# Output-projection bias moved out of the matmul group and into a DRAM copy of x that is built during attention

A Trainium2 kernel in raw Bass, reviewed for correctness before it was run.

## The reference

~~~python
import numpy as np
import jax
import jax.numpy as jnp
def _softmax(x, axis=-1):
    return jax.nn.softmax(x, axis=axis)
def _gelu(x):
    return jax.nn.gelu(x, approximate=True)
def _silu(x):
    return jax.nn.silu(x)
def _sigmoid(x):
    return jax.nn.sigmoid(x)
def _layernorm(x, axis=-1, eps=1e-05):
    m = jnp.mean(x, axis=axis, keepdims=True)
    v = jnp.var(x, axis=axis, keepdims=True)
    return (x - m) / jnp.sqrt(v + eps)
def _scatter_add(tgt, idx, src, axis=0):
    return tgt.at[idx].add(src)
def _segment_sum(src, seg, n):
    return jax.ops.segment_sum(src, seg, n)
kernel_name = 'mk_xattn_ffn_d1_seqx_r2_27e98e'
def setup_inputs(seed: int=0):
    np.random.seed(seed)
    _w = jnp.asarray
    def _rec_inputs():
        import jax
        import jax.numpy as jnp
        _rk = jax.random.key(seed)
        x = 7.22e-05 + 1 * jax.random.normal(jax.random.fold_in(_rk, 1), (1, 4096, 512), jnp.float32)
        _lenS = 4096 - jax.random.randint(jax.random.fold_in(_rk, 7), (1,), 0, max(1, 4096 // 4) + 1, jnp.int32)
        _lenS2 = 3202 - jax.random.randint(jax.random.fold_in(_rk, 8), (1,), 0, max(1, 3202 // 4) + 1, jnp.int32)
        _ctx_1024P = jax.random.normal(jax.random.fold_in(_rk, 11), (1, 16, 512), jnp.float32)
        _ctx_1024c = jax.random.dirichlet(jax.random.fold_in(_rk, 511), 0.3 * jnp.ones((16,), jnp.float32), (1, 3202))
        _ctx_1024t = jnp.einsum('bsk,bkd->bsd', _ctx_1024c, _ctx_1024P)
        _ctx_1024t = _ctx_1024t * jax.lax.rsqrt(jnp.mean(jnp.square(_ctx_1024t)) + 1e-12) * 0.953939
        ctx_1024 = 4.13588e-05 + 0.999923 * (_ctx_1024t + 0.3 * jax.random.normal(jax.random.fold_in(_rk, 611), (1, 3202, 512), jnp.float32))
        return (x, ctx_1024)
    x, ctx_1024 = _rec_inputs()
    def _L0_xattn_setup():
        import jax, jax.numpy as jnp
        import numpy as np
        from math import sqrt
        D_MODEL = 512
        OUT_D = 512
        N_HEADS = 16
        D_HEAD = D_MODEL // N_HEADS
        def _xavier(key, fan_in, fan_out):
            limit = sqrt(6.0 / (fan_in + fan_out))
            return jax.random.uniform(key, (fan_in, fan_out), jnp.float32, -limit, limit)
        key = jax.random.key(seed)
        ks = jax.random.split(key, 7)
        B, L = (4, 1024)
        queries = jax.random.normal(ks[0], (B, L, D_MODEL), jnp.float32)
        keys = jax.random.normal(ks[1], (B, L, D_MODEL), jnp.float32)
        values = jax.random.normal(ks[2], (B, L, D_MODEL), jnp.float32)
        Wq = _xavier(ks[3], D_MODEL, N_HEADS * D_HEAD)
        Wk = _xavier(ks[4], D_MODEL, N_HEADS * D_HEAD)
        Wv = _xavier(ks[5], D_MODEL, N_HEADS * D_HEAD)
        Wo = _xavier(ks[6], N_HEADS * D_HEAD, OUT_D)
        bq = jnp.zeros((N_HEADS * D_HEAD,), jnp.float32)
        bk = jnp.zeros((N_HEADS * D_HEAD,), jnp.float32)
        bv = jnp.zeros((N_HEADS * D_HEAD,), jnp.float32)
        bo = jnp.zeros((OUT_D,), jnp.float32)
        return {'queries': queries, 'keys': keys, 'values': values, 'Wq': Wq, 'bq': bq, 'Wk': Wk, 'bk': bk, 'Wv': Wv, 'bv': bv, 'Wo': Wo, 'bo': bo}
    _L0_xattn_all = _L0_xattn_setup()
    _L0_xattn_in = {k: v for k, v in _L0_xattn_all.items() if k in ('Wq', 'bq', 'Wk', 'bk', 'Wv', 'bv', 'Wo', 'bo')}
    del _L0_xattn_all
    def _L0_ffn_setup():
        import jax, jax.numpy as jnp
        import numpy as np
        IN_F = 512
        OUT_F = 512
        N_EXPERTS = 8
        TOP_K = 2
        key = jax.random.key(seed)
        ks = jax.random.split(key, 5)
        scale_in = 1.0 / np.sqrt(IN_F)
        x = jax.random.normal(ks[0], (4, 1024, IN_F), dtype=jnp.float32)
        W_experts = jax.random.uniform(ks[1], (N_EXPERTS, OUT_F, IN_F), jnp.float32, -scale_in, scale_in)
        b_experts = jax.random.uniform(ks[2], (N_EXPERTS, OUT_F), jnp.float32, -scale_in, scale_in)
        W_router = jax.random.uniform(ks[3], (N_EXPERTS, IN_F), jnp.float32, -scale_in, scale_in)
        b_router = jax.random.uniform(ks[4], (N_EXPERTS,), jnp.float32, -scale_in, scale_in)
        return {'x': x, 'W_experts': W_experts, 'b_experts': b_experts, 'W_router': W_router, 'b_router': b_router}
    _L0_ffn_all = _L0_ffn_setup()
    _L0_ffn_in = {k: v for k, v in _L0_ffn_all.items() if k in ('W_experts', 'b_experts', 'W_router', 'b_router')}
    del _L0_ffn_all
    return {'x': x, 'ctx_1024': ctx_1024, 'L0_xattn_Wq': _L0_xattn_in['Wq'], 'L0_xattn_bq': _L0_xattn_in['bq'], 'L0_xattn_Wk': _L0_xattn_in['Wk'], 'L0_xattn_bk': _L0_xattn_in['bk'], 'L0_xattn_Wv': _L0_xattn_in['Wv'], 'L0_xattn_bv': _L0_xattn_in['bv'], 'L0_xattn_Wo': _L0_xattn_in['Wo'], 'L0_xattn_bo': _L0_xattn_in['bo'], 'L0_ffn_W_experts': _L0_ffn_in['W_experts'], 'L0_ffn_b_experts': _L0_ffn_in['b_experts'], 'L0_ffn_W_router': _L0_ffn_in['W_router'], 'L0_ffn_b_router': _L0_ffn_in['b_router']}
def reference(x, ctx_1024, L0_xattn_Wq, L0_xattn_bq, L0_xattn_Wk, L0_xattn_bk, L0_xattn_Wv, L0_xattn_bv, L0_xattn_Wo, L0_xattn_bo, L0_ffn_W_experts, L0_ffn_b_experts, L0_ffn_W_router, L0_ffn_b_router):
    import jax
    import jax.numpy as jnp
    def _L0_xattn_ref(queries, keys, values, Wq, bq, Wk, bk, Wv, bv, Wo, bo):
        import jax, jax.numpy as jnp
        import numpy as np
        from math import sqrt
        D_MODEL = 512
        OUT_D = 512
        N_HEADS = 16
        D_HEAD = D_MODEL // N_HEADS
        def _xavier(key, fan_in, fan_out):
            limit = sqrt(6.0 / (fan_in + fan_out))
            return jax.random.uniform(key, (fan_in, fan_out), jnp.float32, -limit, limit)
        B, L, _ = queries.shape
        _, S, _ = keys.shape
        H, E = (N_HEADS, D_HEAD)
        q = (queries @ Wq + bq).reshape(B, L, H, E)
        k = (keys @ Wk + bk).reshape(B, S, H, E)
        v = (values @ Wv + bv).reshape(B, S, H, E)
        scale = 1.0 / sqrt(E)
        scores = jnp.einsum('blhe,bshe->bhls', q, k)
        A = jax.nn.softmax(scale * scores, axis=-1)
        out = jnp.einsum('bhls,bshd->blhd', A, v)
        out = out.transpose(0, 2, 1, 3).reshape(B, L, H * E)
        return out @ Wo + bo
    def _L0_ffn_ref(x, W_experts, b_experts, W_router, b_router):
        import jax, jax.numpy as jnp
        import numpy as np
        IN_F = 512
        OUT_F = 512
        N_EXPERTS = 8
        TOP_K = 2
        router_logits = jnp.einsum('bsd,ed->bse', x, W_router) + b_router
        router_weights = jax.nn.softmax(router_logits, axis=-1)
        if TOP_K < N_EXPERTS:
            topk_w, topk_idx = jax.lax.top_k(router_weights, TOP_K)
            sparse = jnp.zeros_like(router_weights)
            router_weights = jnp.take_along_axis(sparse, topk_idx, axis=-1)
            router_weights = sparse.at[..., :].set(0.0)
            b_idx = jnp.arange(sparse.shape[0])[:, None, None]
            s_idx = jnp.arange(sparse.shape[1])[None, :, None]
            router_weights = sparse.at[b_idx, s_idx, topk_idx].set(topk_w)
        expert_out = jnp.einsum('bsd,eod->bseo', x, W_experts) + b_experts
        return jnp.einsum('bseo,bse->bso', expert_out, router_weights)
    x = x + _L0_xattn_ref(_layernorm(x, axis=-1), ctx_1024, ctx_1024, L0_xattn_Wq, L0_xattn_bq, L0_xattn_Wk, L0_xattn_bk, L0_xattn_Wv, L0_xattn_bv, L0_xattn_Wo, L0_xattn_bo)
    x = x + _L0_ffn_ref(_layernorm(x, axis=-1), L0_ffn_W_experts, L0_ffn_b_experts, L0_ffn_W_router, L0_ffn_b_router)
    return x
_drawn_inputs = setup_inputs
def setup_inputs(seed=0):
    import zlib
    import numpy as np
    out = dict(_drawn_inputs(seed))
    spreads = {'L0_xattn_bq': (0.0, 0.287),
     'L0_xattn_bk': (0.0, 0.8),
     'L0_xattn_bv': (0.0, 0.1),
     'L0_xattn_bo': (0.0, 0.1)}
    factors = {'L0_ffn_b_experts': 8.0}
    for name, (base, spread) in spreads.items():
        noise = np.random.default_rng([zlib.crc32(name.encode()), seed]).standard_normal(out[name].shape)
        drawn = base * np.exp(spread * noise) if base else spread * noise
        out[name] = jnp.asarray(drawn.astype(out[name].dtype))
    for name, factor in factors.items():
        out[name] = (out[name] * factor).astype(out[name].dtype)
    return out
~~~

## The kernel before

This version passed the check below.

Parts that the change does not touch are left out, as marked.

~~~python
from contextlib import ExitStack
import concourse.bass as bass
from concourse import mybir
F32 = mybir.dt.float32
F32R = mybir.dt.float32r
U32 = mybir.dt.uint32
ROW = 516
RSTD_AT, SHIFT_AT, MIX_AT = 512, 513, 514
I32 = mybir.dt.int32
ALU = mybir.AluOpType
ACT = mybir.ActivationFunctionType
AX = mybir.AxisListType
ds = bass.ds
P = 128
CH = 512
EPS = 1e-5
HEADS, DH = 16, 32
HG = P // DH
WIDEST = 30.0
SLACK = 1.02
P_RING = 9
FIRST_BANK, SETS, ATTENDED_BANK = 7, (0, 3), 6
REST_TILE, SUM_TILE = 2, 5
PILED = (4, 9, 14, 19)
REST_V_AT, REST_AT = 13, 21
INVERT_AT, NORMALISE_AT = 7, 12
WO_AFTER, REST_AFTER = 3, 5
FILL_FROM, FILL_ITS = 9, 8
REST_V_TILE, BO_TILE = 16, 8
FIRST_HIGH_TILE, FIRST_LOW_AT = 20, 15
AHEAD_TILES = 2
SHIFT_PART = 2
TERMS = ((0, 0), (0, 1), (1, 0))
PIECE_ENDS = (1, 4, 7, 10, 13, 16, 19, 22)
def build_program(nc, x, ctxT, Wq, bq, Wk, bk, Wv, bv, Wo, bo, WeT, be, WrT, br, out):
    L, D = x.shape
    S = ctxT.shape[1]
    KT = D // P
    NG = HEADS // HG
    NC = L // CH
    NSC = -(-S // CH)
    NT = -(-S // P)
    SP_ = NT * P
    LAST = S - (NT - 1) * P
    NE = br.shape[0]
    SCALE = float(DH) ** -0.5
    TPC = CH // P
    def dram(name, shape, dt):
        return nc.dram_tensor(name, shape, dt, kind="Internal").ap()
    kh_d = dram("kh_scratch", [P, NG, SP_], F32)
    kl_d = dram("kl_scratch", [P, NG, SP_], F32)
    v_d = dram("v_scratch", [P, NT, D], F32)
    qh_d = dram("qh_scratch", [P, NG, L], F32)
    ql_d = dram("ql_scratch", [P, NG, L], F32)
    shift_d = dram("shift_scratch", [HG, NG, L], F32)
    o_d = dram("o_scratch", [HEADS, P, KT, 2 * P], F32)
    table = dram("token_rows", [L, 2 * ROW], F32)
    ctx = ExitStack()
    with ctx:
        def sb(name, shape, dt, where=None):
            return (where or ctx).enter_context(nc.sbuf_tensor(name, shape, dt))
        def sem(name):
            return ctx.enter_context(nc.semaphore(name))
        psum = ctx.enter_context(nc.psum_tensor("psum", [P, 8, CH], F32))
# ... lines 65 to 68 left out
        q_st = [until_slots.enter_context(nc.sbuf_tensor("q_st0", [P, HG, CH], F32R, side="right"))]
        q_in = [sem(f"q_in{b}") for b in range(2)]
        projections(nc, ExitStack(), sb, sem, psum, ident, ident_ready, unbounded, locals())
        wo = sb("wo", [P, 2, NG, D], F32R)
        wo_hi, wo_lo = wo[:, 0], wo[:, 1]
        wr = sb("wr", [P, KT, NE], F32)
        bo_pair = sb("bo_pair", [P, D + P], F32R)
        br_all = sb("br_all", [P, NE], F32)
        small_in = sem("small_in")
        wo_in = sem("wo_in")
        rest_in = sem("rest_in")
        wo_hi_ready = sem("wo_hi_ready")
        wo_lo_ready = sem("wo_lo_ready")
        bo_high_ready = sem("bo_high_ready")
        o_stored = sem("o_stored")
        shared_rows = sb("shared_rows", [P, 4, CH], F32)
        last = last_results(sb, sem, dram, shared_rows, o_d, o_stored)
        q_st.append(until_slots.enter_context(nc.sbuf_tensor("q_st1", [P, HG, CH], F32R, side="right")))
        o_in = [sem(f"o_in{b}") for b in range(2)]
        attended_high = sem("attended_high")
# ... lines 89 to 93 left out
def projections(nc, mem, sb0, sem, psum, ident, ident_ready, unbounded, g):
    L, D, S, KT, NG, NC, NSC, NT, LAST, TPC = (g[n] for n in "L D S KT NG NC NSC NT LAST TPC".split())
    x, ctxT, kh_d, kl_d, v_d, qh_d, ql_d, SCALE = (g[n] for n in "x ctxT kh_d kl_d v_d qh_d ql_d SCALE".split())
    last_w = S - (NSC - 1) * CH
    with mem:
        def sb(name, shape, dt):
            return sb0(name, shape, dt, mem)
        w_raw = [sb(f"w_raw_{n}", [P, KT, D], F32) for n in "kvq"]
# ... lines 102 to 175 left out
        K_SUM_BANK, Q_SUM_BANK = 0, 3
        LN_STEPS = TPC + 5
# ... lines 178 to 187 left out
        with nc.Block() as block:
            @block.sync
            def _(sp):
                def load_ctx(c, b, w):
                    sp.dma_start(raw[b][:, :, 0:w], ctx_v[:, :, ds(c * CH, w)]).then_inc(c_in[b], 16)
                def load_x(c, b):
                    for s in range(places):
                        sp.dma_start(xn[b][:, s * per_place:(s + 1) * per_place, :],
                                     x_v[:, ds(c * places + s, 1), :, :].rearrange("p s u d -> p (s u) d")).then_inc(x_in[b], 16)
                for k in range(KT):
                    sp.dma_start(w_raw[0][:, k, :], g["Wk"][k * P:(k + 1) * P, :]).then_inc(first_in[k], 16)
# ... lines 199 to 201 left out
                sp.dma_start(bq_col[:], g["bq"]).then_inc(bias_in, 16)
                sp.dma_start(bv_all[:], g["bv"].rearrange("(o n) -> o n", o=1).to_broadcast([P, D])).then_inc(bias_in, 16)
                load_ctx(1, 1, CH)
                sp.dma_start(w_raw[2][:], g["Wq"].rearrange("(k p) n -> p k n", p=P)).then_inc(w_in[2], 16)
# ... lines 206 to 469 left out
            def _(pe):
                def products(bank, m, n, lhs, rhs):
# ... lines 472 to 474 left out
                    return mm
                def sum_squares(c, bank, w, squared, summed):
                    pe.wait_ge(squared, (c + 1) * NG)
                    for j in range(NG):
# ... lines 479 to 558 left out
                pe.transpose(psum[0:1, K_SUM_BANK, 0:P], norms[:], ident[:]).then_inc(norms_turned, 1)
def last_results(sb, sem, dram, shared_rows, o_d, o_stored):
    recip, o_sb = shared_rows[:, 0, :], [shared_rows[:, 1 + b, :] for b in range(2)]
    spread = sb("spread", [P, CH // DH], F32)
# ... lines 563 to 586 left out
def split_attended_high(act, g, i):
    act.wait_ge(g["o_in"][i // 2 % 2], 16 * (i // 4 + 1))
    if i >= 2:
        act.wait_ge(g["wo_mm"], i - 1)
    act.activation(attended_parts(g["q_st"], i)[0], attended(g["q_st"], i // 2)[:, :, i % 2, :].bitcast(F32), ACT.Copy).then_inc(g["attended_high"], 1)
def split_attended_low(dve, g, i):
    hi, lo = attended_parts(g["q_st"], i)
    dve.wait_ge(g["attended_high"], i + 1)
    dve.tensor_tensor(lo, attended(g["q_st"], i // 2)[:, :, i % 2, :].bitcast(F32), hi.bitcast(F32), ALU.subtract).then_inc(g["attended_low"], 1)
def project_rows(pe, psum, g, i, bank):
    hi, lo = attended_parts(g["q_st"], i)
    NG, wo_hi, wo_lo = g["NG"], g["wo_hi"], g["wo_lo"]
    pe.wait_ge(g["attended_low"], i + 1)
    terms = [(j, A, W) for j in range(NG) for A, W in ((hi, wo_hi), (hi, wo_lo), (lo, wo_hi))]
    bo, picks = g["bo_pair"][:, 0:g["D"]], g["bo_pair"][:, g["D"]:]
    pe.matmul(psum[:, bank, :], picks, bo, start=True, stop=False)
    for t, (j, A, W) in enumerate(terms):
        mm = pe.matmul(psum[:, bank, :], A[:, j, :], W[:, j, :], start=False, stop=t == len(terms) - 1)
    mm.then_inc(g["wo_mm"], 1)
def store_result(eng, a, j, c):
    place = a["o_d"].rearrange("n (a d) k r -> n d a k r", d=DH)
    b, k = c % 2, c // 2
    for h in range(HG):
        eng.dma_start(place[ds(j * HG + h, 1), :, 2 * b:2 * b + 2, ds(k, 1), :].rearrange("o d a x r -> (o d) a (x r)"),
# ... lines 611 to 616 left out
def broadcast_inverses(pool, a, it):
# ... lines 618 to 620 left out
    for h in range(HG):
        pool.dma_start(a["recip"][h * DH:(h + 1) * DH, :], a["inv_d"][h:h + 1, :].to_broadcast([DH, CH])).then_inc(a["inv_in"], 16)
def invert_sums(dve, a, it):
    dve.wait_ge(a["sums_spread"], it * 16 + 16)
# ... lines 625 to 630 left out
def attention(nc, mem, sb0, sem, psum, unbounded, g):
    S, SP_, NG, NC, NT, LAST, SCALE, D, L = (g[n] for n in "S SP_ NG NC NT LAST SCALE D L".split())
    kh_d, kl_d, v_d, qh_d, ql_d, shift_d = (g[n] for n in "kh_d kl_d v_d qh_d ql_d shift_d".split())
    NIT = NG * NC
    NT = NT - 1
    REST = HG * LAST
    REST_ROWS = 2 * DH + REST
    STEPS = NT + 1
    FILLS = 7 + HG
    ident = g["ident"]
    O_BANK, LAST_SUM_BANK = ATTENDED_BANK, FIRST_BANK
    results = g["last"]
    TPC = CH // P
    STORES = HG * 16
    with mem:
        def sb(name, shape, dt):
            return sb0(name, shape, dt, mem)
        k_st = sb("k_st", [P, 2, S], F32R)
        q_st = g["q_st"]
        shift_ones = sb("shift_ones", [P, P], F32R)
        v_st = sb("v_st", [P, NT, P], F32)
        ones = sb("ones", [P, DH], F32)
        bo_raw = sb("bo_raw", [P, D], F32)
        rest_k_raw = sb("rest_k_raw", [P, NG, 2, LAST], F32)
        rest_k = sb("rest_k", [P, NG, 2, 3 * DH], F32R)
        rest_shift = sb("rest_shift", [P, 3 * DH], F32R)
        rest_v = sb("rest_v", [REST_ROWS, NG, P], F32R)
        rest_raw = sb("rest_raw", [REST_ROWS, NG, P], F32)
        rest_probs = sb("rest_probs", [REST_ROWS, CH], F32)
# ... lines 660 to 668 left out
        neg = sb("neg", [P, HG, TPC], F32R)
        cuts = [0, *PIECE_ENDS, NT]
        pieces = [(a, b - a) for a, b in zip(cuts, cuts[1:])]
        K_PIECES = len(pieces)
        piece_of = {a: n for n, (a, _) in enumerate(pieces)}
        filled = sem("filled")
        picks_filled = sem("picks_filled")
        rest_v_stage = sem("rest_v_stage")
        rest_high = sem("rest_high")
        rest_ready = sem("rest_ready")
        rest_k_in = sem("rest_k_in")
        rest_k_built = sem("rest_k_built")
        ma_k_in = sem("ma_k_in")
# ... lines 682 to 695 left out
        exp_done = sem("exp_done")
        pv_done = sem("pv_done")
        added = sem("added")
        sums_ready, sums_copied, o_final, o_left = (results[n] for n in "sums_ready sums_copied o_final o_left".split())
        small_in, wo_in, wo_hi_ready, wo_lo_ready, o_stored = (
            g[n] for n in "small_in wo_in wo_hi_ready wo_lo_ready o_stored".split())
        wo_hi, wo_lo, wr, bo_pair, br_all = (g[n] for n in "wo_hi wo_lo wr bo_pair br_all".split())
        bo_high_ready, rest_in = g["bo_high_ready"], g["rest_in"]
        def load_k(sp, j, first, n, count):
            for part, src in enumerate((kh_d, kl_d)):
                sp.dma_start(k_st[:, part:part + 1, first:first + n].bitcast(F32), src[:, ds(j, 1), first:first + n]).then_inc(count, 16)
        assert LAST == 2
        def place(t):
            return t + (t >= REST_TILE)
        def fills_before(it, t):
            return it * (STEPS + 1) + place(t) + (t >= SUM_TILE)
        def bank(it, t, h):
            return SETS[fills_before(it, t) % 2] + h - 1 if h else FIRST_BANK
        def rest_bank(it):
# ... lines 715 to 735 left out
        def queries_in(it, shifted):
            per = 48 if shifted else 32
            return per * (it // 2 + 1) - (16 if shifted and it % 2 == 0 else 0)
        with nc.Block() as block:
            @block.gpsimd
            def _(pool):
                pool.memset(bo_pair[:, D:].bitcast(F32), 0.0).then_inc(picks_filled, 1)
                pool.wait_ge(picks_filled, 1)
                for r in (0, DH):
                    pool.memset(bo_pair[r:r + 1, D:].bitcast(F32), 1.0).then_inc(picks_filled, 1)
                pool.wait_ge(picks_filled, 3)
                def split_rest(it):
                    pool.wait_ge(exp_done, it * STEPS + REST_TILE + 1)
                    if it > 0:
                        pool.wait_ge(pv_done, (it - 1) * NT + REST_AT + 1)
                    pool.tensor_copy(rest_split[:], rest_probs[:]).then_inc(rest_high, 1)
                    pool.wait_ge(rest_high, it + 1)
                    pool.tensor_tensor(rest_split[DH:DH + REST, :], rest_probs[DH:DH + REST, :],
                                       rest_split[DH:DH + REST, :].bitcast(F32), ALU.subtract).then_inc(rest_ready, 1)
                    pool.wait_ge(rest_ready, it + 1)
                def pile_first(it):
# ... lines 757 to 762 left out
                    for h in range(HG):
                        rows = slice(h * LAST, (h + 1) * LAST)
                        pool.dma_start(out=pile[rows, h, :], in_=rest_probs[rows, :], accum_op=ALU.add).then_inc(piled, 16)
                def pile_up(it, i):
                    t = PILED[i]
                    pool.wait_ge(exp_done, it * STEPS + place(t) + 1)
                    pool.wait_ge(piled, tile_piled(it, i - 1) if i > 1 else rests_piled(it))
                    pool.dma_start(out=pile[:], in_=probs[:, p_slot(it, t)], accum_op=ALU.add).then_inc(piled, 16)
                for it in range(NIT):
                    split_rest(it)
# ... lines 773 to 776 left out
                    if it == 0:
                        pool.wait_ge(wo_in, 16)
                        pool.tensor_copy(wo_hi, wo_raw[:]).then_inc(wo_hi_ready, 1)
                    if it > 0:
                        broadcast_inverses(pool, results, it - 1)
                    pile_up(it, 2)
                    pile_up(it, 3)
                    if it == 0:
                        pool.wait_ge(wo_hi_ready, 1)
                        pool.tensor_tensor(wo_lo, wo_raw[:], wo_hi.bitcast(F32), ALU.subtract).then_inc(wo_lo_ready, 1)
                    if it == 2:
                        pool.wait_ge(bo_high_ready, 1)
                        pool.tensor_tensor(bo_pair[DH:2 * DH, 0:D], bo_raw[DH:2 * DH, :], bo_pair[DH:2 * DH, 0:D].bitcast(F32), ALU.subtract).then_inc(wo_lo_ready, 1)
                        pool.wait_ge(wo_lo_ready, 2)
            @block.sync
            def _(sp):
                def queries(it, b, shifted):
                    load_queries(sp, g, b, it, q_in[b])
                    if shifted:
                        load_shift(sp, g, b, it, q_in[b])
# ... lines 797 to 812 left out
                def fill_table(i):
                    rows = slice(i * L // FILL_ITS, (i + 1) * L // FILL_ITS)
                    sp.dma_start(g["table"][rows, ROW:ROW + D], g["x"][rows, :]).then_inc(g["table_filled"], 16)
                    sp.dma_start(g["table"][rows, ROW + D:2 * ROW], g["x"][rows, 0:ROW - D]).then_inc(g["table_filled"], 16)
                def step(it, shifted):
                    j, c = divmod(it, NC)
                    reload = c == NC - 1 and j + 1 < NG
                    if reload:
                        for n in range(K_PIECES - 1):
                            keys(j + 1, it, n, shifted)
                            values(j + 1, it, n)
                    if it > 0:
                        result(it - 1)
                    if FILL_FROM <= it < FILL_FROM + FILL_ITS:
                        fill_table(it - FILL_FROM)
                    if reload:
                        keys(j + 1, it, K_PIECES - 1, shifted)
                    if it + 2 < NIT:
                        sp.wait_ge(s_ready, (it + 1) * STEPS)
                        queries(it + 2, it % 2, shifted)
                    if reload:
                        values(j + 1, it, K_PIECES - 1)
                def weighted(shifted):
# ... lines 836 to 838 left out
                    for n in range(2, K_PIECES):
# ... lines 840 to 843 left out
                        if n == REST_AFTER:
                            sp.wait_ge(filled, FILLS)
                            for o in (0, DH, 2 * DH):
                                for h in range(HG):
                                    sp.dma_start(rest_raw[o + h * LAST:o + (h + 1) * LAST, :, h * DH:(h + 1) * DH],
                                                 v_d[0:LAST, NT, :].rearrange("p (j x) -> p j x", j=NG)[:, :, h * DH:(h + 1) * DH]).then_inc(rest_in, 16)
                    queries(1, 1, shifted)
                    sp.dma_start(wr[:], g["WrT"].rearrange("(k p) e -> p k e", p=P)).then_inc(small_in, 16)
                    sp.dma_start(bo_raw[:], g["bo"].rearrange("(o n) -> o n", o=1).to_broadcast(list(bo_raw.shape))).then_inc(small_in, 16)
                    sp.dma_start(br_all[:], g["br"].rearrange("(o n) -> o n", o=1).to_broadcast(list(br_all.shape))).then_inc(small_in, 16)
                    for it in range(NIT - 1):
                        step(it, shifted)
                    sp.wait_ge(s_ready, (NIT - 1) * STEPS)
                    load_attended(sp, g, 0)
                    step(NIT - 1, shifted)
# ... lines 859 to 864 left out
                with sp.If(sp.value_load(unbounded[0:1, 0:1], min_val=0, max_val=1) == 1):
# ... lines 866 to 868 left out
                    with sp.Fori(0, NG) as j:
                        sp.wait_ge(ma_mm, j * (NC * TPC * HG * 2))
                        load_k(sp, j, 0, S, ma_k_in)
                        with sp.Fori(0, NC) as c:
# ... lines 873 to 875 left out
                            for h in range(HG):
                                sp.dma_start(shift_d[h, ds(j, 1), ds(c * CH, CH)].rearrange("o (t p) -> p (o t)", p=P),
                                             neg[:, h, :].bitcast(F32), allow_slow_non_contiguous=True).then_inc(ma_stored, 16)
                    sp.wait_ge(ma_stored, NIT * HG * 16)
                    sp.wait_ge(filled, FILLS)
# ... lines 881 to 883 left out
                with sp.Else():
                    weighted(False)
                sp.wait_ge(s_ready, NIT * STEPS)
                load_attended(sp, g, 1)
                sp.wait_ge(o_stored, (NIT - 1) * STORES)
                sp.wait_ge(g["table_filled"], 32 * FILL_ITS)
            @block.scalar
            def _(act):
                act.preload_act_table(ACT.Exp)
                def fetch(it):
                    act.wait_ge(pv_done, (it + 1) * NT)
                    if it > 1:
                        act.wait_ge(o_stored, (it - 1) * STORES)
                    act.activation(o_sb[it % 2], psum[:, O_BANK, :], ACT.Copy).then_inc(o_left, 1)
                def copy_sums(it):
                    act.wait_ge(sums_ready, it + 1)
                    if it > 0:
                        act.wait_ge(o_final, it)
                    act.activation(recip, psum[:, sum_bank(it), :], ACT.Copy).then_inc(sums_copied, 1)
                def rest(it):
                    act.wait_ge(s_ready, it * STEPS + REST_TILE + 1)
# ... lines 905 to 908 left out
                def step(it):
                    for t in range(NT):
# ... lines 911 to 915 left out
                            copy_sums(it - 1)
                        if t == FIRST_HIGH_TILE and it == NIT - 1:
                            split_attended_high(act, g, 0)
                        if it == 0 and t == REST_V_TILE:
                            act.wait_ge(rest_in, 16 * 3 * HG)
                            act.activation(rest_v[:], rest_raw[:], ACT.Copy).then_inc(rest_v_stage, 1)
                        if it == 1 and t == BO_TILE:
                            act.wait_ge(small_in, 48)
                            act.activation(bo_pair[:, 0:D], bo_raw[:], ACT.Copy).then_inc(bo_high_ready, 1)
                        act.wait_ge(s_ready, it * STEPS + place(t) + 1)
                        if it * NT + t >= P_RING:
                            was, u = divmod(it * NT + t - P_RING, NT)
                            act.wait_ge(pv_done, was * NT + u + 1)
                            if u in PILED:
                                act.wait_ge(piled, tile_piled(was, PILED.index(u)))
# ... lines 931 to 933 left out
                        act.activation(probs[:, p, 0, :], psum[:, FIRST_BANK, :], ACT.Exp, bias=-WIDEST, scale=SCALE).then_inc(first_done, 1)
                        act.activation(probs[:, p, 1:HG, :], psum[:, bank(it, t, 1):bank(it, t, 1) + HG - 1, :], ACT.Exp, bias=-WIDEST, scale=SCALE).then_inc(exp_done, 1)
                for it in range(NIT):
                    step(it)
# ... lines 938 to 940 left out
            def _(dve):
# ... lines 942 to 971 left out
                def build_rest_keys():
                    dve.wait_ge(rest_k_in, 32)
                    for h in range(HG):
                        dve.tensor_copy(rest_places(h), rest_k_raw[h * DH:(h + 1) * DH].rearrange("p j a x -> p (j a) x").unsqueeze(2)
                                        .to_broadcast([DH, NG * 2, 3, LAST])).then_inc(rest_k_built, 1)
                def add(it, k):
                    t = summed[k + 2]
# ... lines 979 to 988 left out
                def merge(it):
# ... lines 990 to 992 left out
                    dve.wait_ge(added, it * adds + tile_adds + 1)
                    dve.wait_ge(piled, tile_piled(it, len(PILED) - 1))
                    nc.vector.tensor_tensor(total[:], total[:], pile[:], ALU.add).then_inc(added, 1)
                def step(it):
                    for k in range(tile_adds):
                        if k == REST_V_AT and it == 0:
                            dve.wait_ge(rest_v_stage, 1)
                            dve.tensor_tensor(rest_v[2 * DH:], rest_raw[2 * DH:], rest_v[2 * DH:].bitcast(F32), ALU.subtract).then_inc(rest_v_stage, 1)
                        add(it, k)
                        if it > 0:
# ... lines 1003 to 1010 left out
                for it in range(NIT):
                    if it == 1:
                        dve.wait_ge(wo_lo_ready, 1)
                    step(it)
                split_attended_low(dve, g, 1)
            @block.tensor
            def _(pe):
# ... lines 1018 to 1053 left out
                def weigh_rest(it):
# ... lines 1055 to 1057 left out
                    nc.tensor.matmul(psum[:, O_BANK, :], rest_v[:, it // NC, :], rest_split[:], start=False, stop=False)
                def over_keys(bank, lhs, rhs, start, stop):
                    for h in range(HG):
                        mm = nc.tensor.matmul(psum[h * DH:(h + 1) * DH, bank, :], lhs(h), rhs(h), start=start, stop=stop)
# ... lines 1062 to 1074 left out
                def sum_probs(it):
                    pe.wait_ge(added, (it + 1) * adds)
                    over_keys(sum_bank(it), lambda h: ones[:], lambda h: even_sums[it % 2][:, h, :], True, True).then_inc(sums_ready, 1)
                def ahead(it, t, shifted):
                    if t >= NT:
# ... lines 1080 to 1119 left out
                    pe.wait_ge(filled, FILLS)
                    for it in range(NIT):
                        step(it, True)
                with pe.Else():
                    for it in range(NIT):
                        step(it, False)
                pe.wait_ge(wo_lo_ready, 2)
                pe.wait_ge(exp_done, NIT * STEPS)
                project_rows(pe, psum, g, 0, 0)
                sum_probs(NIT - 1)
def routed_experts(nc, sb, sem, psum, ident, g):
    L, D, KT, NE = (g[n] for n in "L D KT NE".split())
    NTL = L // P
    K = 2
    NS = (L + NE * (P - 1)) // P
# ... lines 1135 to 1149 left out
    shared = locals()
    with g["until_slots"]:
        route_tokens(nc, ExitStack(), sb, sem, psum, ident, g, shared)
    mix_experts(nc, ExitStack(), sb, sem, psum, ident, g, shared)
def route_tokens(nc, mem, sb0, sem, psum, ident, g, h):
    D, KT, NG, NE = (g[n] for n in "D KT NG NE".split())
    x, WeT, wr, br_all = (g[n] for n in "x WeT wr br_all".split())
    small_in, results, psum_sums = g["small_in"], g["last"], psum[:, 7, :]
    LAST = (HEADS // HG) * (g["L"] // CH) - 1
    STORES = HG * 16
    NTL, K, table, we_hi, we_lo, picked, before, mix = (h[n] for n in "NTL K table we_hi we_lo picked before mix".split())
    lane, number, own, rows_stored = (h[n] for n in "lane number own rows_stored".split())
    mix_ready, mix_stored = h["mix_ready"], h["mix_stored"]
    G4 = 4
    NGR = NTL // G4
    TURN = 2
    ROUTE, SHARE, SCALE, CHOOSE, COUNT, EXPS, WEIGHTS = 6, 7, 5, 8, 10, 10, 11
    STEPS = (NGR - 1) * G4 + WEIGHTS + 1
    WO_BANKS, T_BANK, PART_BANK, R_BANK = 4, 4, 6, 7
    RING = 3
    def root_step(q):
        return (q + 1) * G4 + (q == NGR - 1)
    with mem:
        def sb(name, shape, dt):
            return sb0(name, shape, dt, mem)
        we_raw = [sb(f"we_raw{b}", [P, D], F32) for b in range(RING)]
# ... lines 1176 to 1221 left out
        def split_low(eng, n, done):
            k, e = piece(n)
            eng.wait_ge(we_hi_ready, n + 1)
            eng.tensor_tensor(we_lo[:, k, e, :], we_raw[n % RING][:], we_hi[:, k, e, :].bitcast(F32), ALU.subtract).then_inc(done, 1)
        with nc.Block() as block:
            @block.sync
            def _(sp):
                def load_x(i):
                    sp.dma_start(xb[i % RING][:], x[i * P:(i + 1) * P, :]).then_inc(x_in[i % RING], 16)
                def store_rows(q):
                    sp.wait_ge(rows_ready, q + 1)
                    sp.dma_start(table[q * G4 * P:(q + 1) * G4 * P, 0:MIX_AT].rearrange("(u p) c -> p u c", p=P),
                                 rows[q % 2][:, :, 0:MIX_AT]).then_inc(rows_stored[q % 2], 16)
                def store_mix(q):
                    sp.wait_ge(mix_ready, q + 1)
# ... lines 1237 to 1252 left out
            def _(pool):
                def load_piece(n):
                    k, e = piece(n)
                    if n >= RING:
                        lo_of_piece(pool, n - RING)
                    pool.dma_start(we_raw[n % RING][:], WeT[k * P:(k + 1) * P, e * D:(e + 1) * D]).then_inc(we_in[n % RING], 16)
                for n in range(RING):
                    load_piece(n)
                pool.iota(number[:], [[1, NE]], base=0, channel_multiplier=0, allow_small_or_imprecise_dtypes=True).then_inc(counted, 1)
                pool.iota(h["lane_wide"][:], [[1, P + 1]], base=0, channel_multiplier=0, allow_small_or_imprecise_dtypes=True).then_inc(counted, 1)
                pool.iota(own[:], [[1, 1]], base=0, channel_multiplier=1, allow_small_or_imprecise_dtypes=True).then_inc(counted, 1)
                for i in range(2, NTL + 1, 2):
                    split_low(pool, i - 1, we_lo_pool)
# ... lines 1266 to 1269 left out
            def _(act):
                def split_high(n):
                    k, e = piece(n)
                    act.wait_ge(we_in[n % RING], 16 * (n // RING + 1))
                    act.activation(we_hi[:, k, e, :], we_raw[n % RING][:], ACT.Copy).then_inc(we_hi_ready, 1)
                def root(q):
                    act.wait_ge(var_ready, q + 1)
# ... lines 1277 to 1279 left out
                def copy_turned(i):
# ... lines 1281 to 1284 left out
                    act.activation(turned_rows[:, :, u * P:(u + 1) * P], psum[:, T_BANK + i % 2, :].rearrange("p (k n) -> p k n", k=KT),
                                   ACT.Copy).then_inc(copied, 1)
                def copy_parts(q):
                    act.wait_ge(parted, q + 1)
                    if q:
                        act.wait_ge(routed, 1 + q)
                    act.activation(parts[:], psum[:, PART_BANK, :], ACT.Copy).then_inc(parts_copied, 1)
                def exps(q):
                    act.wait_ge(below_ready, q + 1)
# ... lines 1294 to 1322 left out
            def _(dve):
# ... lines 1324 to 1328 left out
                def residual(i):
                    q, u = divmod(i, G4)
                    dve.wait_ge(wo_mm, i + 1)
                    dve.wait_ge(x_in[i % RING], 16 * (i // RING + 1))
                    if u == 0 and q >= 2:
                        dve.wait_ge(rows_stored[q % 2], 16 * (q // 2))
                    row = rows[q % 2][:, u, 0:D]
                    dve.tensor_tensor(row, psum[:, i % WO_BANKS, :], xb[i % RING][:], ALU.add).then_inc(y_done, 1)
                    dve.wait_ge(y_done, i + 1)
                    n[0] += 1
# ... lines 1339 to 1355 left out
                def choose(q):
# ... lines 1357 to 1369 left out
                    dve.wait_ge(chain, n[0])
                    dve.tensor_tensor(below[:], top[:], top[:, :, 0:1].to_broadcast([P, G4, 8]), ALU.subtract).then_inc(below_ready, 1)
                def count(q):
                    for u in range(G4):
# ... lines 1374 to 1384 left out
                    step(dve.tensor_reduce(total[:], below[:], AX.X, ALU.add))
                    step(dve.reciprocal(total[:], total[:]))
                    dve.tensor_tensor(mix[:, q * G4:(q + 1) * G4, :], below[:, :, 0:K], total[:].unsqueeze(2).to_broadcast([P, G4, K]),
                                      ALU.mult).then_inc(mix_ready, 1)
                def beside(i):
                    if i == 0:
                        dve.wait_ge(small_in, 48)
                        step(dve.memset(wr_wide[:], 0.0))
                        dve.tensor_copy(wr_wide[:, :, 0:NE], wr[:]).then_inc(router_ready, 1)
                        dve.memset(all_one, 1.0).then_inc(router_ready, 1)
                    if i == 1:
                        for b in range(2):
                            step(dve.memset(rows[b][:, :, D:ROW], 0.0))
# ... lines 1398 to 1435 left out
            def _(pe):
# ... lines 1437 to 1458 left out
                    pe.wait_ge(parts_copied, q + 1)
                    if q:
                        pe.wait_ge(below_ready, q)
                    for u in range(G4):
                        mm = pe.matmul(psum[:, R_BANK, u * NE:(u + 1) * NE], parts[:, u * P:(u + 1) * P], fold[:], start=True, stop=True)
                    mm.then_inc(routed, 1)
                pe.wait_ge(small_in, 48)
                for i in range(STEPS):
                    if 0 < i < NTL:
                        project(i)
                    if i == 2:
                        pe.wait_ge(router_ready, 2)
                        pe.wait_ge(results["o_final"], LAST + 1)
# ... lines 1472 to 1480 left out
def mix_experts(nc, mem, sb0, sem, psum, ident, g, h):
# ... lines 1482 to 1486 left out
    NGR = NTL // G4
    HOLD, RES = 6, 3
    AHEAD = 2
    MARKS_OVER = 3
    FAR_FIRST = 2
    RANK_BANK, COUNT_BANK, PLACE_BANK, T_BANK = 0, 1, 2, 4
    OUT_BANKS = (6, 7, 0, 1)
    SKIPPED = float(1 << 20)
    halves = table.rearrange("n (s c) -> (n s) c", s=2)
    NT2 = K * NS
    NSE = NS + NS % 2
    with mem:
        def sb(name, shape, dt):
            return sb0(name, shape, dt, mem)
        be_all = sb("be_all", [P, NE, D], F32)
# ... lines 1502 to 1550 left out
        with nc.Block(no_gpsimd_drain=True) as block:
            @block.sync
            def _(sp):
                for e in range(NE):
                    sp.dma_start(be_all[:, e, :], g["be"][e:e + 1, :].to_broadcast([P, D])).then_inc(be_in, 16)
                sp.wait_ge(be_in, 16 * NE)
            @block.gpsimd
            def _(pool):
                def gather(s):
# ... lines 1560 to 1568 left out
                    if k == 0 or n < HOLD:
                        pool.indirect_dma_start(out=hold[s % HOLD][:, 0:ROW], out_offset=None, in_=halves[:, :],
                                                in_offset=bass.IndirectOffsetOnAxis(ap=near[k][:, n:n + 1], axis=0),
                                                bounds_check=2 * L - 1, oob_is_err=False).then_inc(near_in[s % HOLD], 16)
                    else:
                        pool.indirect_dma_start(out=hold[s % HOLD][:, :], out_offset=None, in_=table[:, :],
                                                in_offset=bass.IndirectOffsetOnAxis(ap=whole[:, n:n + 1], axis=0),
                                                bounds_check=L - 1, oob_is_err=False).then_inc(near_in[s % HOLD], 16)
                def scatter(s):
                    k, n = kn(s)
                    pool.wait_ge(final_done, s + 1)
                    if k == 0:
                        pool.indirect_dma_start(out=halves[:, :], out_offset=bass.IndirectOffsetOnAxis(ap=far[0][:, n:n + 1], axis=0),
                                                in_=res[s % RES], in_offset=None,
                                                bounds_check=2 * L - 1, oob_is_err=False).then_inc(scattered[s % RES], 16)
                    else:
                        pool.indirect_dma_start(out=out[:, :], out_offset=bass.IndirectOffsetOnAxis(ap=whole[:, n:n + 1], axis=0),
                                                in_=res[s % RES][:, 0:D], in_offset=None,
                                                bounds_check=L - 1, oob_is_err=False).then_inc(scattered[s % RES], 16)
                pool.iota(token[:], [[P, NTL]], base=1, channel_multiplier=1, allow_small_or_imprecise_dtypes=True).then_inc(counted, 1)
                for s in range(HOLD):
                    gather(s)
                def gather_far(n):
                    pool.indirect_dma_start(out=hold[(NS + n) % HOLD][:, ROW:2 * ROW], out_offset=None, in_=halves[:, :],
                                            in_offset=bass.IndirectOffsetOnAxis(ap=far[1][:, n:n + 1], axis=0),
                                            bounds_check=2 * L - 1, oob_is_err=False).then_inc(far_in[n], 16)
                for s in range(NT2):
                    scatter(s)
# ... lines 1597 to 1784 left out
_DRAM = ["x", "ctxT", "Wq", "bq", "Wk", "bk", "Wv", "bv", "Wo", "bo", "WeT", "be", "WrT", "br"]
def kernel(x, ctx_1024, L0_xattn_Wq, L0_xattn_bq, L0_xattn_Wk, L0_xattn_bk, L0_xattn_Wv, L0_xattn_bv,
# ... lines 1787 to 1801 left out
    for name, a in zip(_DRAM, laid_out):
        a = np.ascontiguousarray(a)
        arrays[f"in_{name}"] = a
        aps.append(nc.dram_tensor(f"in_{name}", a.shape, mybir.dt.from_np(a.dtype), kind="ExternalInput").ap())
    out = nc.dram_tensor("out", x.shape, F32, kind="ExternalOutput").ap()
# ... lines 1807 to 1810 left out
~~~

## The change

The output-projection bias `bo` no longer enters through an extra high/low matmul at the head of every `project_rows` group. Instead, during attention's later iterations, the sync engine copies x in eight slabs of 512 rows into the scratch `xb_d`, and GpSimd adds a broadcast `bo` to each slab with an accumulating DMA. `route_tokens` then loads its residual rows from `xb_d` instead of `x`. This saves one matmul per projected tile, the `bo_pair` and `bo_raw` buffers, and the engine work that split the bias.

~~~diff
--- before.py
+++ after.py
@@ -25,9 +25,10 @@
 REST_V_AT, REST_AT = 13, 21
 INVERT_AT, NORMALISE_AT = 7, 12
 WO_AFTER, REST_AFTER = 3, 5
 FILL_FROM, FILL_ITS = 9, 8
-REST_V_TILE, BO_TILE = 16, 8
+BIAS_FROM, BIAS_ITS = 19, 8
+REST_V_TILE = 16
 FIRST_HIGH_TILE, FIRST_LOW_AT = 20, 15
 AHEAD_TILES = 2
 SHIFT_PART = 2
 TERMS = ((0, 0), (0, 1), (1, 0))
@@ -53,8 +54,9 @@
     qh_d = dram("qh_scratch", [P, NG, L], F32)
     ql_d = dram("ql_scratch", [P, NG, L], F32)
     shift_d = dram("shift_scratch", [HG, NG, L], F32)
     o_d = dram("o_scratch", [HEADS, P, KT, 2 * P], F32)
+    xb_d = dram("biased_rows", [L, D], F32)
     table = dram("token_rows", [L, 2 * ROW], F32)
     ctx = ExitStack()
     with ctx:
         def sb(name, shape, dt, where=None):
@@ -71,16 +73,16 @@
         projections(nc, ExitStack(), sb, sem, psum, ident, ident_ready, unbounded, locals())
         wo = sb("wo", [P, 2, NG, D], F32R)
         wo_hi, wo_lo = wo[:, 0], wo[:, 1]
         wr = sb("wr", [P, KT, NE], F32)
-        bo_pair = sb("bo_pair", [P, D + P], F32R)
         br_all = sb("br_all", [P, NE], F32)
         small_in = sem("small_in")
         wo_in = sem("wo_in")
         rest_in = sem("rest_in")
         wo_hi_ready = sem("wo_hi_ready")
         wo_lo_ready = sem("wo_lo_ready")
-        bo_high_ready = sem("bo_high_ready")
+        x_copied = sem("x_copied")
+        x_biased = sem("x_biased")
         o_stored = sem("o_stored")
         shared_rows = sb("shared_rows", [P, 4, CH], F32)
         last = last_results(sb, sem, dram, shared_rows, o_d, o_stored)
         q_st.append(until_slots.enter_context(nc.sbuf_tensor("q_st1", [P, HG, CH], F32R, side="right")))
@@ -597,12 +599,10 @@
     hi, lo = attended_parts(g["q_st"], i)
     NG, wo_hi, wo_lo = g["NG"], g["wo_hi"], g["wo_lo"]
     pe.wait_ge(g["attended_low"], i + 1)
     terms = [(j, A, W) for j in range(NG) for A, W in ((hi, wo_hi), (hi, wo_lo), (lo, wo_hi))]
-    bo, picks = g["bo_pair"][:, 0:g["D"]], g["bo_pair"][:, g["D"]:]
-    pe.matmul(psum[:, bank, :], picks, bo, start=True, stop=False)
     for t, (j, A, W) in enumerate(terms):
-        mm = pe.matmul(psum[:, bank, :], A[:, j, :], W[:, j, :], start=False, stop=t == len(terms) - 1)
+        mm = pe.matmul(psum[:, bank, :], A[:, j, :], W[:, j, :], start=t == 0, stop=t == len(terms) - 1)
     mm.then_inc(g["wo_mm"], 1)
 def store_result(eng, a, j, c):
     place = a["o_d"].rearrange("n (a d) k r -> n d a k r", d=DH)
     b, k = c % 2, c // 2
@@ -649,9 +649,8 @@
         q_st = g["q_st"]
         shift_ones = sb("shift_ones", [P, P], F32R)
         v_st = sb("v_st", [P, NT, P], F32)
         ones = sb("ones", [P, DH], F32)
-        bo_raw = sb("bo_raw", [P, D], F32)
         rest_k_raw = sb("rest_k_raw", [P, NG, 2, LAST], F32)
         rest_k = sb("rest_k", [P, NG, 2, 3 * DH], F32R)
         rest_shift = sb("rest_shift", [P, 3 * DH], F32R)
         rest_v = sb("rest_v", [REST_ROWS, NG, P], F32R)
@@ -671,9 +670,8 @@
         pieces = [(a, b - a) for a, b in zip(cuts, cuts[1:])]
         K_PIECES = len(pieces)
         piece_of = {a: n for n, (a, _) in enumerate(pieces)}
         filled = sem("filled")
-        picks_filled = sem("picks_filled")
         rest_v_stage = sem("rest_v_stage")
         rest_high = sem("rest_high")
         rest_ready = sem("rest_ready")
         rest_k_in = sem("rest_k_in")
@@ -698,10 +696,10 @@
         added = sem("added")
         sums_ready, sums_copied, o_final, o_left = (results[n] for n in "sums_ready sums_copied o_final o_left".split())
         small_in, wo_in, wo_hi_ready, wo_lo_ready, o_stored = (
             g[n] for n in "small_in wo_in wo_hi_ready wo_lo_ready o_stored".split())
-        wo_hi, wo_lo, wr, bo_pair, br_all = (g[n] for n in "wo_hi wo_lo wr bo_pair br_all".split())
-        bo_high_ready, rest_in = g["bo_high_ready"], g["rest_in"]
+        wo_hi, wo_lo, wr, br_all = (g[n] for n in "wo_hi wo_lo wr br_all".split())
+        x_copied, x_biased, rest_in = g["x_copied"], g["x_biased"], g["rest_in"]
         def load_k(sp, j, first, n, count):
             for part, src in enumerate((kh_d, kl_d)):
                 sp.dma_start(k_st[:, part:part + 1, first:first + n].bitcast(F32), src[:, ds(j, 1), first:first + n]).then_inc(count, 16)
         assert LAST == 2
@@ -738,13 +736,8 @@
             return per * (it // 2 + 1) - (16 if shifted and it % 2 == 0 else 0)
         with nc.Block() as block:
             @block.gpsimd
             def _(pool):
-                pool.memset(bo_pair[:, D:].bitcast(F32), 0.0).then_inc(picks_filled, 1)
-                pool.wait_ge(picks_filled, 1)
-                for r in (0, DH):
-                    pool.memset(bo_pair[r:r + 1, D:].bitcast(F32), 1.0).then_inc(picks_filled, 1)
-                pool.wait_ge(picks_filled, 3)
                 def split_rest(it):
                     pool.wait_ge(exp_done, it * STEPS + REST_TILE + 1)
                     if it > 0:
                         pool.wait_ge(pv_done, (it - 1) * NT + REST_AT + 1)
@@ -783,12 +776,14 @@
                     pile_up(it, 3)
                     if it == 0:
                         pool.wait_ge(wo_hi_ready, 1)
                         pool.tensor_tensor(wo_lo, wo_raw[:], wo_hi.bitcast(F32), ALU.subtract).then_inc(wo_lo_ready, 1)
-                    if it == 2:
-                        pool.wait_ge(bo_high_ready, 1)
-                        pool.tensor_tensor(bo_pair[DH:2 * DH, 0:D], bo_raw[DH:2 * DH, :], bo_pair[DH:2 * DH, 0:D].bitcast(F32), ALU.subtract).then_inc(wo_lo_ready, 1)
-                        pool.wait_ge(wo_lo_ready, 2)
+                    if BIAS_FROM <= it < BIAS_FROM + BIAS_ITS:
+                        n = it - BIAS_FROM
+                        rows = slice(n * L // BIAS_ITS, (n + 1) * L // BIAS_ITS)
+                        pool.wait_ge(x_copied, 16 * (n + 1))
+                        pool.dma_start(out=g["xb_d"][rows, :], in_=g["bo"].rearrange("(o n) -> o n", o=1).to_broadcast([L // BIAS_ITS, D]),
+                                       accum_op=ALU.add).then_inc(x_biased, 16)
             @block.sync
             def _(sp):
                 def queries(it, b, shifted):
                     load_queries(sp, g, b, it, q_in[b])
@@ -822,8 +817,12 @@
                             keys(j + 1, it, n, shifted)
                             values(j + 1, it, n)
                     if it > 0:
                         result(it - 1)
+                    if BIAS_FROM - 1 <= it < BIAS_FROM - 1 + BIAS_ITS:
+                        n = it - BIAS_FROM + 1
+                        rows = slice(n * L // BIAS_ITS, (n + 1) * L // BIAS_ITS)
+                        sp.dma_start(g["xb_d"][rows, :], g["x"][rows, :]).then_inc(x_copied, 16)
                     if FILL_FROM <= it < FILL_FROM + FILL_ITS:
                         fill_table(it - FILL_FROM)
                     if reload:
                         keys(j + 1, it, K_PIECES - 1, shifted)
@@ -848,9 +847,8 @@
                                     sp.dma_start(rest_raw[o + h * LAST:o + (h + 1) * LAST, :, h * DH:(h + 1) * DH],
                                                  v_d[0:LAST, NT, :].rearrange("p (j x) -> p j x", j=NG)[:, :, h * DH:(h + 1) * DH]).then_inc(rest_in, 16)
                     queries(1, 1, shifted)
                     sp.dma_start(wr[:], g["WrT"].rearrange("(k p) e -> p k e", p=P)).then_inc(small_in, 16)
-                    sp.dma_start(bo_raw[:], g["bo"].rearrange("(o n) -> o n", o=1).to_broadcast(list(bo_raw.shape))).then_inc(small_in, 16)
                     sp.dma_start(br_all[:], g["br"].rearrange("(o n) -> o n", o=1).to_broadcast(list(br_all.shape))).then_inc(small_in, 16)
                     for it in range(NIT - 1):
                         step(it, shifted)
                     sp.wait_ge(s_ready, (NIT - 1) * STEPS)
@@ -886,8 +884,9 @@
                 sp.wait_ge(s_ready, NIT * STEPS)
                 load_attended(sp, g, 1)
                 sp.wait_ge(o_stored, (NIT - 1) * STORES)
                 sp.wait_ge(g["table_filled"], 32 * FILL_ITS)
+                sp.wait_ge(x_biased, 16 * BIAS_ITS)
             @block.scalar
             def _(act):
                 act.preload_act_table(ACT.Exp)
                 def fetch(it):
@@ -918,11 +917,8 @@
                             split_attended_high(act, g, 0)
                         if it == 0 and t == REST_V_TILE:
                             act.wait_ge(rest_in, 16 * 3 * HG)
                             act.activation(rest_v[:], rest_raw[:], ACT.Copy).then_inc(rest_v_stage, 1)
-                        if it == 1 and t == BO_TILE:
-                            act.wait_ge(small_in, 48)
-                            act.activation(bo_pair[:, 0:D], bo_raw[:], ACT.Copy).then_inc(bo_high_ready, 1)
                         act.wait_ge(s_ready, it * STEPS + place(t) + 1)
                         if it * NT + t >= P_RING:
                             was, u = divmod(it * NT + t - P_RING, NT)
                             act.wait_ge(pv_done, was * NT + u + 1)
@@ -1122,9 +1118,9 @@
                         step(it, True)
                 with pe.Else():
                     for it in range(NIT):
                         step(it, False)
-                pe.wait_ge(wo_lo_ready, 2)
+                pe.wait_ge(wo_lo_ready, 1)
                 pe.wait_ge(exp_done, NIT * STEPS)
                 project_rows(pe, psum, g, 0, 0)
                 sum_probs(NIT - 1)
 def routed_experts(nc, sb, sem, psum, ident, g):
@@ -1152,9 +1148,9 @@
         route_tokens(nc, ExitStack(), sb, sem, psum, ident, g, shared)
     mix_experts(nc, ExitStack(), sb, sem, psum, ident, g, shared)
 def route_tokens(nc, mem, sb0, sem, psum, ident, g, h):
     D, KT, NG, NE = (g[n] for n in "D KT NG NE".split())
-    x, WeT, wr, br_all = (g[n] for n in "x WeT wr br_all".split())
+    xb_d, WeT, wr, br_all = (g[n] for n in "xb_d WeT wr br_all".split())
     small_in, results, psum_sums = g["small_in"], g["last"], psum[:, 7, :]
     LAST = (HEADS // HG) * (g["L"] // CH) - 1
     STORES = HG * 16
     NTL, K, table, we_hi, we_lo, picked, before, mix = (h[n] for n in "NTL K table we_hi we_lo picked before mix".split())
@@ -1226,9 +1222,9 @@
         with nc.Block() as block:
             @block.sync
             def _(sp):
                 def load_x(i):
-                    sp.dma_start(xb[i % RING][:], x[i * P:(i + 1) * P, :]).then_inc(x_in[i % RING], 16)
+                    sp.dma_start(xb[i % RING][:], xb_d[i * P:(i + 1) * P, :]).then_inc(x_in[i % RING], 16)
                 def store_rows(q):
                     sp.wait_ge(rows_ready, q + 1)
                     sp.dma_start(table[q * G4 * P:(q + 1) * G4 * P, 0:MIX_AT].rearrange("(u p) c -> p u c", p=P),
                                  rows[q % 2][:, :, 0:MIX_AT]).then_inc(rows_stored[q % 2], 16)
@@ -1387,9 +1383,9 @@
                     dve.tensor_tensor(mix[:, q * G4:(q + 1) * G4, :], below[:, :, 0:K], total[:].unsqueeze(2).to_broadcast([P, G4, K]),
                                       ALU.mult).then_inc(mix_ready, 1)
                 def beside(i):
                     if i == 0:
-                        dve.wait_ge(small_in, 48)
+                        dve.wait_ge(small_in, 32)
                         step(dve.memset(wr_wide[:], 0.0))
                         dve.tensor_copy(wr_wide[:, :, 0:NE], wr[:]).then_inc(router_ready, 1)
                         dve.memset(all_one, 1.0).then_inc(router_ready, 1)
                     if i == 1:
@@ -1461,9 +1457,9 @@
                         pe.wait_ge(below_ready, q)
                     for u in range(G4):
                         mm = pe.matmul(psum[:, R_BANK, u * NE:(u + 1) * NE], parts[:, u * P:(u + 1) * P], fold[:], start=True, stop=True)
                     mm.then_inc(routed, 1)
-                pe.wait_ge(small_in, 48)
+                pe.wait_ge(small_in, 32)
                 for i in range(STEPS):
                     if 0 < i < NTL:
                         project(i)
                     if i == 2:
~~~

## The check

The check is the build for the chip, then a run in the instruction-level simulator with its race detector on. The run must end, and the outputs must be finite and agree with the reference within bounds. The ways it can end:

A. it passes
B. a data race: two accesses to the same memory (SBUF, PSUM or DRAM) that nothing orders, a PSUM bank conflict among them
C. a semaphore race: a wait that different increments can meet, or an increment or clear that is not ordered with a wait and can change what the wait sees
D. deadlock or hang: instructions wait on each other for ever, whether the build finds the cycle, the simulator stops, or the run times out
E. NaN or inf turns up in an output or on the way
F. wrong values: finite, but they differ from the reference by more than the check allows
G. a read of memory that was never written or still holds another tile's data, or an access out of bounds
H. the build refuses the kernel: no space, an operand or instruction that the hardware rules do not allow, or a check of the builder such as low-precision accumulation
I. the chip stops the program with an error

## The review, before the run

Sizes: L=4096, D=512, NG=4, NC=8, so NIT=32. Each of the `BIAS_ITS = 8` slabs is 512 rows, or 1 MiB.

**Projection group.** The bias matmul carried `start=True`. Now `start=t == 0` puts it on the first of 12 terms, which covers the same 128 partitions and 512 columns. Safe.

**`wo_lo_ready`.** The bias-low increment is gone, leaving one from `wo_lo`. PE now waits for 1, and DVE's wait at `it == 1` was already 1. Safe.

**`small_in`.** Two loads remain (`wr`, `br_all`), giving 32. The DVE and PE waits in `route_tokens` both became 32, and the ScalarE wait of 48 was removed. Both waits take the full total. Safe.

**Space and semaphore count.** `bo_pair` and `bo_raw` are gone. Two semaphores were removed and two added.

**Trips.** Copies run in sync steps 18..25, and `step` covers 0..31 in both branches of the `If`. Adds run in pool iterations 19..26. That is eight of each, so `x_biased` ends at 128, as `sp.wait_ge(x_biased, 16 * BIAS_ITS)` asks. This is a total wait and precedes every `load_x` from `xb_d`. Safe.

**Deadlock.** Copy n needs `result(17+n)`, which needs pool's broadcast in iteration 18+n. The pool wait for copy n comes in iteration 19+n. No cycle.

**Accumulating DMA.** It is issued from GpSimd, fp32 to fp32. The destination rows are named once and only the source repeats through `to_broadcast`. Slabs are disjoint. Shapes are 512×512 on both sides. x+bo in fp32 is at least as accurate as the old split.

**`x_copied`.** This deserves the least trust. All eight copies increment one semaphore: `sp.dma_start(g["xb_d"][rows, :], g["x"][rows, :]).then_inc(x_copied, 16)`. Pool waits on partial counts: `pool.wait_ge(x_copied, 16 * (n + 1))`. That is sound only if copy n+1 cannot increment before copy n has finished.

The sync engine never waits on `x_copied`. Copy n is issued in step 18+n. Copy n+1 is issued in step 19+n, behind `result(18+n)`. That result needs the normalised output, which needs `broadcast_inverses(pool, results, it - 1)` in pool iteration 19+n. In pool's program that broadcast stands before `pile_up(it, 2)`, `pile_up(it, 3)` and the wait for copy n. So nothing sync waits for implies that pool has passed its wait for copy n. The `s_ready` wait between the two copies comes from PE and says nothing about them.

With n=0: pool waits for 16 in iteration 19, behind `pile_up(it, 3)`, which needs the exp of tile 19. Copy 1 is released by normalisation, around add 12 of the same iteration. Both copies may therefore have been issued when the wait is evaluated. The 16 can be fifteen from copy 0 and one from copy 1, or all from copy 1. Pool would then add `bo` into rows that copy 0 can still overwrite. The same holds for n=0..3, 5 and 6; only the last wait takes a full total.

Sharing the SP queue does not help. The Trainium skill's DMA page says completion is not FIFO per issuing engine, and asks for one semaphore per in-flight slot. The kernel keeps to that elsewhere: `first_in[k]`, `c_in[b]`, `x_in[i % RING]`, `far_in[n]`. `table_filled` is shared, but is only awaited at its total.

The remaining doubt is whether the detector treats same-queue copies as completing in order. `o_stored` also has a partial wait in `fetch`, and the body of `result`, which may hold a guard, is not shown. Timing in the simulator would probably leave the values right, so the failure would be a semaphore report before any wrong number.

Chances: A 0.31, B 0.06, C 0.54, D 0.02, E 0.01, F 0.02, G 0.01, H 0.02, I 0.01.

Forecast: C

## The result

The version failed with a semaphore race.

~~~text
SemaphoreRace: SP (I-4415) increments semaphore 158:x_copied from 16 to 32 and is not ordered after Pool (I-2999)'s wait for it >= 16, which can be met by SP (I-4406) (incremented it to 16) and also by this update: on hardware the wait may pass after either.
~~~

## The repair

A later version passed the same check. Against the failing version:

~~~diff
--- before.py
+++ after.py
@@ -815,18 +815,20 @@
                     if reload:
                         for n in range(K_PIECES - 1):
                             keys(j + 1, it, n, shifted)
                             values(j + 1, it, n)
                     if it > 0:
                         result(it - 1)
                     if BIAS_FROM - 1 <= it < BIAS_FROM - 1 + BIAS_ITS:
                         n = it - BIAS_FROM + 1
                         rows = slice(n * L // BIAS_ITS, (n + 1) * L // BIAS_ITS)
+                        if n:
+                            sp.wait_ge(x_copied, 16 * n)
                         sp.dma_start(g["xb_d"][rows, :], g["x"][rows, :]).then_inc(x_copied, 16)
                     if FILL_FROM <= it < FILL_FROM + FILL_ITS:
                         fill_table(it - FILL_FROM)
                     if reload:
                         keys(j + 1, it, K_PIECES - 1, shifted)
                     if it + 2 < NIT:
                         sp.wait_ge(s_ready, (it + 1) * STEPS)
                         queries(it + 2, it % 2, shifted)
                     if reload:
~~~

## Why

The fault is a partial wait on a semaphore that several DMAs in flight may share. Sync issues eight copies, each with `sp.dma_start(g["xb_d"][rows, :], g["x"][rows, :]).then_inc(x_copied, 16)`. GpSimd waits for copy n with `pool.wait_ge(x_copied, 16 * (n + 1))` before the accumulating DMA on the same rows. Nothing in the changed code made sync hold copy n+1 until copy n had landed, or until GpSimd had passed its wait for copy n.

The values in the message count out to trips. `BIAS_FROM` is 19, so sync issues copy n in step 18+n and GpSimd waits for it in iteration 19+n. The wait for 16 is therefore n=0, in GpSimd iteration 19. The increment to 16 is copy 0, from step 18, and the increment from 16 to 32 is copy 1, from step 19.

In step 19, sync calls `result(18)` and then issues copy 1. On GpSimd, iteration 19 runs `broadcast_inverses(pool, results, it - 1)`, then `pile_up(it, 2)` and `pile_up(it, 3)`, and only then the wait. Even if `result(18)` depends on that broadcast, the broadcast stands before the wait, so it does not show that the wait has passed. Both copies can be in flight when the wait is evaluated. A count of 16 may then come from part of copy 0 and part of copy 1, so it does not mean that copy 0 has landed. This is what the tool reports: the wait "can be met by" the first increment "and also by this update".

The repair puts `if n:` and `sp.wait_ge(x_copied, 16 * n)` in front of each copy. Copy n is issued only when the count has reached 16·n. By induction that count consists of copies 0 to n−1 in full, so at most one copy is in flight at a time. A count of 16·(n+1) can then first be reached only when copy n is complete.

The repair does not order copy n+1 after GpSimd's wait. It orders copy n+1 after copy n, and that is enough: however late GpSimd looks, a count of at least 16·(n+1) means that slab n has landed. This cures the fault and does not merely silence the check. No cycle is added, because the new wait is for copies that sync itself has already issued, the latest one step earlier.

The repair has no other lines. The rest of the first change kept its form in the version that passed: the projection group without the bias matmul, the `small_in` and `wo_lo_ready` counts, the accumulating DMAs, and the final `sp.wait_ge(x_biased, 16 * BIAS_ITS)`. That last wait asks for the full total of 128, so the shared `x_biased` is harmless. The printed wait on the shared `table_filled`, `32 * FILL_ITS`, also takes the full total.

One semaphore per slab would remove the ambiguity as well, in a kernel that has that many semaphores left (not run).

The message names only the pair n=0 and n=1. The arithmetic is the same for later pairs, but no run shows a report on them. The evidence also does not show whether any value came out wrong in the failing version, nor what the added waits cost.

## On a chip

It could do harm on a chip: the Trainium skill's "DMA: Bandwidth & Descriptors" says DMAs from one queue need not complete in order, and reports stale reads on trn2 where two DMAs in flight shared one semaphore. Here the accumulate could read rows of `xb_d` that the copy has not yet written, or the late copy could overwrite the biased rows, giving wrong residuals. How often two copies, issued one step apart, would really overlap is not shown.

## The review in hindsight

The review forecast C and named the pair of copies that the tool reported. The deciding step was to ask what sync waits for between two copies, and to place that against GpSimd's own program order: the broadcast stands before "the wait for copy n". From this it concluded that "nothing sync waits for implies that pool has passed its wait for copy n".

It did not stop at the fact that both copies leave on the same queue. It used the rule that completion is not FIFO per issuing engine, and compared the shared `x_copied` with semaphores held per slot, such as `x_in[i % RING]`. It also separated `table_filled`, whose printed wait is at its total.

Two doubts were left open: whether the detector takes same-queue copies as ordered, and whether the body of `result` holds a guard. The run answered the first for this pair, since two SP increments were reported as able to meet one wait. It also shows that nothing in `result` orders copy 1 after GpSimd's wait. It does not show what guards the partial wait on `o_stored`. The remark that the values would probably come out right was not tested by the run.

## What to carry to other kernels

When a series of DMAs increments one semaphore, check every wait for less than the total. Find what stops the next DMA from being issued before the earlier one has landed; sharing a queue is not an answer. If nothing does, and the wait counts the earlier one but not the next, it is safe to make the issuer wait for the earlier count before the next issue, or to give each transfer in flight its own semaphore. For a wait on the full total, check that the total counts every increment that the semaphore receives.
